# First version of a three-layer attention recommender: hand-synchronised five-engine pipeline with looped embedding gathers, folded query-key products and a DNN tail

A Trainium2 kernel in raw Bass, reviewed for correctness before it was run.

## The reference

~~~python
import numpy as np
import jax
import jax.numpy as jnp
def _softmax(x, axis=-1):
    return jax.nn.softmax(x, axis=axis)
def _gelu(x):
    return jax.nn.gelu(x, approximate=True)
def _silu(x):
    return jax.nn.silu(x)
def _sigmoid(x):
    return jax.nn.sigmoid(x)
def _layernorm(x, axis=-1, eps=1e-05):
    m = jnp.mean(x, axis=axis, keepdims=True)
    v = jnp.var(x, axis=axis, keepdims=True)
    return (x - m) / jnp.sqrt(v + eps)
def _scatter_add(tgt, idx, src, axis=0):
    return tgt.at[idx].add(src)
def _segment_sum(src, seg, n):
    return jax.ops.segment_sum(src, seg, n)
kernel_name = 'mk_rec_standalone_d1_rec_r8_655b7a'
def setup_inputs(seed: int=0):
    np.random.seed(seed)
    _w = jnp.asarray
    def _rec_inputs():
        import jax
        import jax.numpy as jnp
        _rk = jax.random.key(seed)
        r_x = jax.random.randint(jax.random.fold_in(_rk, 1), (2048, 24), 0, 1000, jnp.int32)
        return r_x
    r_x = _rec_inputs()
    def _L0_rec_setup():
        import jax, jax.numpy as jnp
        import numpy as np
        FIELD_DIMS = [1000] * 24
        OFFSETS = np.concatenate([[0], np.cumsum(FIELD_DIMS)[:-1]]).astype(np.int64)
        NUM_FIELDS = len(FIELD_DIMS)
        EMBED_DIM = 128
        N_ATT_LAYERS = 3
        N_HEADS = 2
        key = jax.random.key(seed)
        ks = jax.random.split(key, 10)
        B = 2048
        F, E = (NUM_FIELDS, EMBED_DIM)
        D = F * E
        x = jax.random.randint(ks[0], (B, F), 0, 1000, dtype=jnp.int64)
        emb_table = jax.random.normal(ks[1], (sum(FIELD_DIMS), E), jnp.float32) * 0.05
        Wq = jax.random.normal(ks[2], (N_ATT_LAYERS, E, E), jnp.float32) * (1.0 / np.sqrt(E))
        Wk = jax.random.normal(ks[3], (N_ATT_LAYERS, E, E), jnp.float32) * (1.0 / np.sqrt(E))
        Wv = jax.random.normal(ks[4], (N_ATT_LAYERS, E, E), jnp.float32) * (1.0 / np.sqrt(E))
        final_w = jax.random.normal(ks[5], (D, 1), jnp.float32) * 0.0001
        W1 = jax.random.normal(ks[6], (D, 32), jnp.float32) * (1.0 / np.sqrt(D))
        b1 = jnp.zeros((32,), jnp.float32)
        W2 = jax.random.normal(ks[7], (32, 32), jnp.float32) * (1.0 / np.sqrt(32))
        b2 = jnp.zeros((32,), jnp.float32)
        W3 = jax.random.normal(ks[8], (32, 1), jnp.float32) * (1.0 / np.sqrt(32))
        b3 = jnp.zeros((1,), jnp.float32)
        return dict(x=x, emb_table=emb_table, Wq=Wq, Wk=Wk, Wv=Wv, final_w=final_w, W1=W1, b1=b1, W2=W2, b2=b2, W3=W3, b3=b3)
    _L0_rec_all = _L0_rec_setup()
    _L0_rec_in = {k: v for k, v in _L0_rec_all.items() if k in ('emb_table', 'Wq', 'Wk', 'Wv', 'final_w', 'W1', 'b1', 'W2', 'b2', 'W3', 'b3')}
    del _L0_rec_all
    return {'r_x': r_x, 'L0_rec_emb_table': _L0_rec_in['emb_table'], 'L0_rec_Wq': _L0_rec_in['Wq'], 'L0_rec_Wk': _L0_rec_in['Wk'], 'L0_rec_Wv': _L0_rec_in['Wv'], 'L0_rec_final_w': _L0_rec_in['final_w'], 'L0_rec_W1': _L0_rec_in['W1'], 'L0_rec_b1': _L0_rec_in['b1'], 'L0_rec_W2': _L0_rec_in['W2'], 'L0_rec_b2': _L0_rec_in['b2'], 'L0_rec_W3': _L0_rec_in['W3'], 'L0_rec_b3': _L0_rec_in['b3']}
def reference(r_x, L0_rec_emb_table, L0_rec_Wq, L0_rec_Wk, L0_rec_Wv, L0_rec_final_w, L0_rec_W1, L0_rec_b1, L0_rec_W2, L0_rec_b2, L0_rec_W3, L0_rec_b3):
    import jax
    import jax.numpy as jnp
    def _L0_rec_ref(x, emb_table, Wq, Wk, Wv, final_w, W1, b1, W2, b2, W3, b3):
        import jax, jax.numpy as jnp
        import numpy as np
        FIELD_DIMS = [1000] * 24
        OFFSETS = np.concatenate([[0], np.cumsum(FIELD_DIMS)[:-1]]).astype(np.int64)
        NUM_FIELDS = len(FIELD_DIMS)
        EMBED_DIM = 128
        N_ATT_LAYERS = 3
        N_HEADS = 2
        B, F = x.shape
        E, H = (EMBED_DIM, N_HEADS)
        dh = E // H
        ids = x + jnp.asarray(OFFSETS)
        e = emb_table[ids]
        att = e
        for l in range(N_ATT_LAYERS):
            Q = (att @ Wq[l]).reshape(B, F, H, dh)
            K = (att @ Wk[l]).reshape(B, F, H, dh)
            V = (att @ Wv[l]).reshape(B, F, H, dh)
            scores = jnp.einsum('bfhd,bghd->bhfg', Q, K)
            probs = jax.nn.softmax(scores, axis=-1)
            out = jnp.einsum('bhfg,bghd->bfhd', probs, V).reshape(B, F, E)
            att = out + att
        att_out = att.reshape(B, F * E) @ final_w
        d = e.reshape(B, F * E)
        h = jax.nn.relu(d @ W1 + b1)
        h = jax.nn.relu(h @ W2 + b2)
        dnn_out = jax.nn.sigmoid(h @ W3 + b3)
        return jax.nn.sigmoid(att_out + dnn_out)
    y = _L0_rec_ref(r_x, L0_rec_emb_table, L0_rec_Wq, L0_rec_Wk, L0_rec_Wv, L0_rec_final_w, L0_rec_W1, L0_rec_b1, L0_rec_W2, L0_rec_b2, L0_rec_W3, L0_rec_b3)
    return y
_drawn_inputs = setup_inputs
def setup_inputs(seed=0):
    import zlib
    import numpy as np
    out = dict(_drawn_inputs(seed))
    spreads = {'L0_rec_b1': (0.0, 0.8), 'L0_rec_b2': (0.0, 0.8)}
    factors = {'L0_rec_emb_table': 8.0,
     'L0_rec_Wq': 8.0,
     'L0_rec_Wk': 8.0,
     'L0_rec_Wv': 8.0,
     'L0_rec_final_w': 8.0,
     'L0_rec_W1': 8.0,
     'L0_rec_W2': 8.0,
     'L0_rec_W3': 8.0}
    for name, (base, spread) in spreads.items():
        noise = np.random.default_rng([zlib.crc32(name.encode()), seed]).standard_normal(out[name].shape)
        drawn = base * np.exp(spread * noise) if base else spread * noise
        out[name] = jnp.asarray(drawn.astype(out[name].dtype))
    for name, factor in factors.items():
        out[name] = (out[name] * factor).astype(out[name].dtype)
    return out
~~~

## The kernel

A first version; none has passed the check yet.

The kernel runs the whole recommender in one launch. It gathers embeddings in 32 iterations of 64 batch rows, transposes them to put the embedding on the partitions, and pushes 12 jobs (three layers, four stages) per iteration through a software pipeline over TensorE, ScalarE and VectorE. Wq and Wk are folded per head into one matrix, so scores need one projection. Probabilities are transposed in 32x32 blocks and placed block-diagonally so that one matmul serves four batch rows. The first DNN layer accumulates in four PSUM quadrants beside the attention work, and a short tail finishes both branches.

~~~python
import concourse.bass as bass
from concourse import mybir
from contextlib import ExitStack
def attention_recommender_kernel(
    nc: bass.Bass,
    x: bass.AP,
    emb_table: bass.AP,
    Wq: bass.AP,
    Wk: bass.AP,
    Wv: bass.AP,
    final_w: bass.AP,
    W1: bass.AP,
    b1: bass.AP,
    W2: bass.AP,
    b2: bass.AP,
    W3: bass.AP,
    b3: bass.AP,
    consts: bass.AP,
    out: bass.AP,
):
    fp32 = mybir.dt.float32
    i32 = mybir.dt.int32
    ALU = mybir.AluOpType
    ACT = mybir.ActivationFunctionType
    AX = mybir.AxisListType
    B, F = x.shape
    E = emb_table.shape[1]
    L = Wq.shape[0]
    HID = W1.shape[1]
    H = 2
    DH = E // H
    P = 128
    Q = 32
    QB = P // Q
    SB = 16
    T = SB // QB
    NS = 4
    ITB = NS * SB
    NI = B // ITB
    JOBS = L * NS
    LAST = NI - 1
    ROWS = SB * F
    GPS = ROWS // P
    NG = B * F // P
    PREP = JOBS - NS
    DNN0 = 4
    DNN_SLOTS = 3
    FM = F // QB
    CH = 512
    x_rows = x.rearrange("b f -> (b f)").rearrange("(c n p) -> n c p", c=NG // P, p=P)
    w1_v = W1.rearrange("(f e) h -> e f h", f=F)
    fw_v = final_w.rearrange("(f e) o -> f (e o)", f=F)
    ctx = ExitStack()
    with ctx:
        def sb(name, shape, dt=fp32):
            return ctx.enter_context(nc.sbuf_tensor(name, shape, dt))
        def pb(name, shape):
            return ctx.enter_context(nc.psum_tensor(name, shape, fp32))
        def sem(name):
            return ctx.enter_context(nc.semaphore(name))
        cst = sb("cst", [P, P + HID + 3])
        ident = cst[:, 0:P]
        fold = cst[:, P:P + HID]
        field_base = cst[:, P + HID:P + HID + 3]
        wq_sb = sb("wq_sb", [P, L, E])
        wk_sb = sb("wk_sb", [P, L, E])
        wv_sb = sb("wv_sb", [P, L, E])
        wqT = sb("wqT", [P, L, E])
        wkT = sb("wkT", [P, L, E])
        mT = sb("mT", [P, L, H, E])
        w1_sb = sb("w1_sb", [P, F, HID])
        fw_rows = sb("fw_rows", [F, E])
        fwT = sb("fwT", [P, F])
        b1_sb = sb("b1_sb", [HID, 1])
        b2_sb = sb("b2_sb", [HID, 1])
        b3_sb = sb("b3_sb", [1, 1])
        w2_sb = sb("w2_sb", [HID, HID])
        w3_sb = sb("w3_sb", [HID, 1])
        ones = sb("ones", [P, 1])
        x_int = sb("x_int", [P, NG // P, P], i32)
        x_f = sb("x_f", [P, NG // P, P])
        ids = sb("ids", [P, NG], i32)
        ids_now = sb("ids_now", [P, NS * GPS], i32)
        rows = sb("rows", [P, NS * GPS, E])
        eT = sb("eT", [P, NS, SB, Q])
        attT = sb("attT", [P, NS, SB, Q])
        keys = sb("keys", [P, H, SB, F])
        values = sb("values", [P, 3, T, E])
        centred = sb("centred", [P, 2, T * H, F])
        probs = sb("probs", [P, 2, T * H, Q])
        probsT = sb("probsT", [P, 2, T * H, Q])
        blocks = sb("blocks", [P, 3, T * H, QB, F])
        row_max = sb("row_max", [P, T * H])
        row_sum = sb("row_sum", [P, T * H])
        row_inv = sb("row_inv", [P, T * H])
        weighted = sb("weighted", [P, SB, F])
        att_part = sb("att_part", [P, B])
        h1_part = sb("h1_part", [P, B])
        h1 = sb("h1", [HID, B])
        h2 = sb("h2", [HID, B])
        dnn = sb("dnn", [1, B])
        logit = sb("logit", [1, B])
        y = sb("y", [1, B])
        keys_ps = pb("keys_ps", [P, H, 512])
        values_ps = pb("values_ps", [P, T, E])
        scores_ps = pb("scores_ps", [P, 2, 512])
        out_ps = pb("out_ps", [P, 512])
        turn_ps = pb("turn_ps", [P, 512])
        dnn_ps = pb("dnn_ps", [P, 512])
        loaded = sem("loaded")
        x_loaded = sem("x_loaded")
        cst_loaded = sem("cst_loaded")
        zeroed = sem("zeroed")
        x_float = sem("x_float")
        x_turned = sem("x_turned")
        ids_ready = sem("ids_ready")
        w_turned = sem("w_turned")
        w_copied = sem("w_copied")
        m_done = sem("m_done")
        m_copied = sem("m_copied")
        ids_copied = sem("ids_copied")
        gathered = [sem(f"gathered{s}") for s in range(NS)]
        rows_turned = sem("rows_turned")
        e_copied = sem("e_copied")
        keys_done = sem("keys_done")
        keys_copied = sem("keys_copied")
        values_done = sem("values_done")
        values_copied = sem("values_copied")
        scores_done = sem("scores_done")
        maxed = sem("maxed")
        centred_done = sem("centred_done")
        exp_done = sem("exp_done")
        summed = sem("summed")
        inverted = sem("inverted")
        normed = sem("normed")
        probs_turned = sem("probs_turned")
        blocks_done = sem("blocks_done")
        out_done = sem("out_done")
        att_done = sem("att_done")
        weighted_done = sem("weighted_done")
        part_done = sem("part_done")
        dnn_done = sem("dnn_done")
        dnn_copied = sem("dnn_copied")
        tail_pe = sem("tail_pe")
        h1_done = sem("h1_done")
        h2_done = sem("h2_done")
        sig_done = sem("sig_done")
        logit_done = sem("logit_done")
        y_done = sem("y_done")
        stored = sem("stored")
        N_ZEROED = 6
        block = ctx.enter_context(nc.Block())
        @block.sync
        def _(sp):
            sp.dma_start(x_int[:], x_rows).then_inc(x_loaded, 16)
            sp.dma_start(cst[:], consts).then_inc(cst_loaded, 16)
            sp.dma_start(wq_sb[:], Wq.rearrange("l e n -> e l n")).then_inc(loaded, 16)
            sp.dma_start(wk_sb[:], Wk.rearrange("l e n -> e l n")).then_inc(loaded, 16)
            sp.dma_start(fw_rows[:], fw_v).then_inc(loaded, 16)
            sp.dma_start(wv_sb[:], Wv.rearrange("l e n -> e l n")).then_inc(loaded, 16)
            sp.dma_start(w1_sb[:], w1_v).then_inc(loaded, 16)
            sp.dma_start(w2_sb[:], W2).then_inc(loaded, 16)
            sp.dma_start(w3_sb[:], W3).then_inc(loaded, 16)
            sp.dma_start(b1_sb[:], b1[:, None]).then_inc(loaded, 16)
            sp.dma_start(b2_sb[:], b2[:, None]).then_inc(loaded, 16)
            sp.dma_start(b3_sb[:], b3[:, None]).then_inc(loaded, 16)
            sp.wait_ge(y_done, B // CH)
            sp.dma_start(out.rearrange("b o -> o b"), y[:]).then_inc(stored, 16)
            sp.wait_ge(stored, 16)
        N_LOADED = 16 * 10
        @block.gpsimd
        def _(pool):
            def gather_iteration(i, first):
                if not first:
                    pool.wait_ge(gathered[NS - 1], 16 * GPS * i)
                nc.gpsimd.tensor_copy(ids_now[:], ids[:, bass.ds(i * (NS * GPS), NS * GPS)]).then_inc(ids_copied, 1)
                pool.wait_ge(ids_copied, i + 1)
                for s in range(NS):
                    if not first:
                        pool.wait_ge(rows_turned, (i - 1) * NS + s + 1)
                    for k in range(GPS):
                        nc.gpsimd.indirect_dma_start(
                            out=rows[:, s * GPS + k, :], out_offset=None, in_=emb_table,
                            in_offset=bass.IndirectOffsetOnAxis(ap=ids_now[:, s * GPS + k:s * GPS + k + 1], axis=0),
                        ).then_inc(gathered[s], 16)
            nc.gpsimd.memset(blocks[:], 0.0).then_inc(zeroed, 1)
            nc.gpsimd.memset(ones[:], 1.0).then_inc(zeroed, 1)
            pool.wait_ge(ids_ready, NG // P)
            gather_iteration(0, True)
            with pool.Fori(1, NI) as i:
                gather_iteration(i, False)
        @block.tensor
        def _(pe):
            def turn_rows(i, s):
                n = i * NS + s
                pe.wait_ge(gathered[s], (i + 1) * (16 * GPS))
                pe.wait_ge(e_copied, n + 1)
                for k in range(GPS):
                    last = nc.tensor.transpose(turn_ps[:, k * P:(k + 1) * P], rows[:, s * GPS + k, :], ident)
                last.then_inc(rows_turned, 1)
            def slot(i, c, first=False, drain=False):
                k = i * JOBS + c
                if not (first and c < 1) and c - 1 < JOBS:
                    b = (c - 1) % JOBS
                    src = eT if b < NS else attT
                    st = b % NS
                    pe.wait_ge(keys_copied, k)
                    if not (first and c < 3):
                        pe.wait_ge(centred_done, k - 2)
                    for m in range(SB):
                        q, t = m % QB, m // QB
                        last = nc.tensor.matmul(
                            scores_ps[q * Q:(q + 1) * Q, b % 2, t * H * F:(t + 1) * H * F].rearrange(
                                "p (h g) -> p h g", h=H),
                            src[:, st, m, :], keys[:, :, m, :], start=True, stop=True)
                    last.then_inc(scores_done, 1)
                if not drain:
                    lay, st = c // NS, c % NS
                    src = eT if lay == 0 else attT
                    if lay == 0:
                        pe.wait_ge(e_copied, i * NS + st + 2)
                    else:
                        pe.wait_ge(att_done, k - NS + 1)
                    for h in range(H):
                        last = nc.tensor.matmul(
                            keys_ps[:, h, 0:ROWS].rearrange("p (b f) -> p b f", b=SB),
                            mT[:, lay, h, :], src[:, st, :, 0:F], start=True, stop=True)
                    last.then_inc(keys_done, 1)
                if not (first and c < 3):
                    b = (c - 3) % JOBS
                    pe.wait_ge(blocks_done, k - 2)
                    pe.wait_ge(values_copied, k - 2)
                    if not (first and c < 4):
                        pe.wait_ge(att_done, k - 3)
                    for t in range(T):
                        for h in range(H):
                            last = nc.tensor.matmul(
                                out_ps[h * DH:(h + 1) * DH, t * QB * F:(t + 1) * QB * F],
                                values[:, b % 3, t, h * DH:(h + 1) * DH],
                                blocks[:, b % 3, t * H + h, :, :], start=True, stop=True)
                    last.then_inc(out_done, 1)
                if not drain:
                    if not (first and c < 1):
                        pe.wait_ge(values_copied, k)
                    for t in range(T):
                        last = nc.tensor.matmul(
                            values_ps[:, t, :], src[:, st, t * QB:(t + 1) * QB, :].rearrange("p b f -> p (b f)"),
                            wv_sb[:, lay, :], start=True, stop=True)
                    last.then_inc(values_done, 1)
                if not drain and DNN0 <= c < DNN0 + DNN_SLOTS:
                    if c == DNN0 and not first:
                        pe.wait_ge(dnn_copied, i)
                    step = FM // DNN_SLOTS
                    for m in range((c - DNN0) * step, (c - DNN0 + 1) * step):
                        for q in range(QB):
                            f = m * QB + q
                            last = nc.tensor.matmul(
                                dnn_ps[q * Q:(q + 1) * Q, 0:ITB], w1_sb[:, f, :],
                                eT[:, :, :, f], start=(m == 0), stop=(m == FM - 1))
                    if c == DNN0 + DNN_SLOTS - 1:
                        last.then_inc(dnn_done, 1)
            pe.wait_ge(cst_loaded, 16)
            for c in range(NG // P):
                pe.wait_ge(x_float, c + 1)
                if c:
                    pe.wait_ge(ids_ready, c)
                nc.tensor.transpose(turn_ps[:, 0:P], x_f[:, c, :], ident).then_inc(x_turned, 1)
            pe.wait_ge(loaded, N_LOADED)
            for lay in range(L):
                if lay:
                    pe.wait_ge(w_copied, lay)
                nc.tensor.transpose(out_ps[:, 0:P], wq_sb[:, lay, :], ident)
                nc.tensor.transpose(out_ps[:, P:2 * P], wk_sb[:, lay, :], ident).then_inc(w_turned, 1)
                pe.wait_ge(w_copied, lay + 1)
                if lay:
                    pe.wait_ge(m_copied, lay)
                for h in range(H):
                    last = nc.tensor.matmul(keys_ps[:, h, 0:E], wkT[h * DH:(h + 1) * DH, lay, :],
                                            wqT[h * DH:(h + 1) * DH, lay, :], start=True, stop=True)
                last.then_inc(m_done, 1)
            pe.wait_ge(ids_ready, NG // P)
            nc.tensor.transpose(turn_ps[:, 0:F], fw_rows[:, :], ident[0:F, 0:F]).then_inc(m_done, 1)
            pe.wait_ge(m_copied, L)
            pe.wait_ge(zeroed, N_ZEROED)
            for s in range(NS):
                turn_rows(0, s)
            for c in range(JOBS):
                slot(0, c, first=True)
                if c >= PREP:
                    turn_rows(1, c - PREP)
            with pe.Fori(1, LAST) as i:
                for c in range(JOBS):
                    slot(i, c)
                    if c >= PREP:
                        turn_rows(i + 1, c - PREP)
            for c in range(JOBS):
                slot(LAST, c)
            for c in range(JOBS, JOBS + 3):
                slot(LAST, c, drain=True)
            pe.wait_ge(dnn_copied, NI)
            pe.wait_ge(part_done, NI * NS)
            for c in range(B // CH):
                col = slice(c * CH, (c + 1) * CH)
                if c:
                    pe.wait_ge(y_done, c)
                nc.tensor.matmul(keys_ps[0:HID, 0, :], fold, h1_part[:, col], start=True, stop=True)
                nc.tensor.matmul(out_ps[0:1, :], ones[:], att_part[:, col], start=True, stop=True).then_inc(tail_pe, 1)
                pe.wait_ge(h1_done, c + 1)
                nc.tensor.matmul(keys_ps[0:HID, 1, :], w2_sb[:], h1[:, col], start=True, stop=True).then_inc(tail_pe, 1)
                pe.wait_ge(h2_done, c + 1)
                nc.tensor.matmul(turn_ps[0:1, :], w3_sb[:], h2[:, col], start=True, stop=True).then_inc(tail_pe, 1)
        @block.scalar
        def _(act):
            def copy_rows(i, s, first):
                act.wait_ge(rows_turned, i * NS + s + 1)
                if not first:
                    act.wait_ge(dnn_done, i)
                    act.wait_ge(att_done, (i - 1) * JOBS + s + 1)
                nc.scalar.copy(eT[:, s, :, 0:F],
                               turn_ps[:, 0:ROWS].rearrange("p (b f) -> p b f", b=SB)).then_inc(e_copied, 1)
            def slot(i, c, first=False, drain=False):
                k = i * JOBS + c
                if not (first and c < 1) and c - 1 < JOBS:
                    b = (c - 1) % JOBS
                    act.wait_ge(values_done, k)
                    if not (first and c < 4):
                        act.wait_ge(out_done, k - 3)
                    nc.scalar.copy(values[:, b % 3, :, :], values_ps[:, :, :]).then_inc(values_copied, 1)
                if not (first and c < 2) and c - 2 < JOBS:
                    b = (c - 2) % JOBS
                    act.wait_ge(probs_turned, k - 1)
                    if not (first and c < 5):
                        act.wait_ge(out_done, k - 4)
                    for q in range(QB):
                        p = slice(q * Q, (q + 1) * Q)
                        last = nc.scalar.copy(blocks[p, b % 3, :, q, :], probsT[p, b % 2, :, 0:F])
                    last.then_inc(blocks_done, 1)
                if not (first and c < 1) and c - 1 < JOBS:
                    b = (c - 1) % JOBS
                    act.wait_ge(centred_done, k)
                    if not (first and c < 3):
                        act.wait_ge(probs_turned, k - 2)
                    nc.scalar.activation(probs[:, b % 2, :, 0:F], centred[:, b % 2, :, :],
                                         ACT.Exp).then_inc(exp_done, 1)
                if not drain:
                    act.wait_ge(keys_done, k + 1)
                    if not (first and c < 1):
                        act.wait_ge(scores_done, k)
                    nc.scalar.copy(keys[:].rearrange("p h b f -> p h (b f)"), keys_ps[:, :, 0:ROWS]).then_inc(keys_copied, 1)
                if not drain and c == DNN0 + DNN_SLOTS:
                    act.wait_ge(dnn_done, i + 1)
                    nc.scalar.copy(h1_part[:, bass.ds(i * ITB, ITB)], dnn_ps[:, 0:ITB]).then_inc(dnn_copied, 1)
            for lay in range(L):
                act.wait_ge(w_turned, lay + 1)
                nc.scalar.copy(wqT[:, lay, :], out_ps[:, 0:P])
                nc.scalar.copy(wkT[:, lay, :], out_ps[:, P:2 * P]).then_inc(w_copied, 1)
                act.wait_ge(m_done, lay + 1)
                nc.scalar.copy(mT[:, lay, :, :], keys_ps[:, :, 0:E]).then_inc(m_copied, 1)
            act.wait_ge(m_done, L + 1)
            nc.scalar.copy(fwT[:], turn_ps[:, 0:F]).then_inc(e_copied, 1)
            act.wait_ge(zeroed, N_ZEROED)
            for s in range(NS):
                copy_rows(0, s, True)
            for c in range(JOBS):
                slot(0, c, first=True)
                if c >= PREP:
                    copy_rows(1, c - PREP, False)
            with act.Fori(1, LAST) as i:
                for c in range(JOBS):
                    slot(i, c)
                    if c >= PREP:
                        copy_rows(i + 1, c - PREP, False)
            for c in range(JOBS):
                slot(LAST, c)
            for c in range(JOBS, JOBS + 3):
                slot(LAST, c, drain=True)
            for c in range(B // CH):
                col = slice(c * CH, (c + 1) * CH)
                act.wait_ge(tail_pe, 3 * c + 1)
                nc.scalar.activation(h1[:, col], keys_ps[0:HID, 0, :], ACT.Relu, bias=b1_sb[:]).then_inc(h1_done, 1)
                act.wait_ge(tail_pe, 3 * c + 2)
                nc.scalar.activation(h2[:, col], keys_ps[0:HID, 1, :], ACT.Relu, bias=b2_sb[:]).then_inc(h2_done, 1)
                act.wait_ge(tail_pe, 3 * c + 3)
                nc.scalar.activation(dnn[:, col], turn_ps[0:1, :], ACT.Sigmoid, bias=b3_sb[:]).then_inc(sig_done, 1)
                act.wait_ge(logit_done, c + 1)
                nc.scalar.activation(y[:, col], logit[:, col], ACT.Sigmoid).then_inc(y_done, 1)
        @block.vector
        def _(dve):
            def slot(i, c, first=False):
                k = i * JOBS + c
                if not (first and c < 1) and c - 1 < JOBS:
                    b = (c - 1) % JOBS
                    sc = scores_ps[:, b % 2, 0:T * H * F].rearrange("p (a g) -> p a g", g=F)
                    dve.wait_ge(scores_done, k)
                    nc.vector.reduce_max(row_max[:], sc, axis=AX.X).then_inc(maxed, 1)
                    dve.wait_ge(maxed, k)
                    if not (first and c < 3):
                        dve.wait_ge(exp_done, k - 2)
                    nc.vector.tensor_tensor(centred[:, b % 2, :, :], sc,
                                            row_max[:].unsqueeze(2).to_broadcast([P, T * H, F]),
                                            ALU.subtract).then_inc(centred_done, 1)
                    dve.wait_ge(exp_done, k)
                    nc.vector.reduce_sum(row_sum[:], probs[:, b % 2, :, 0:F], axis=AX.X).then_inc(summed, 1)
                    dve.wait_ge(summed, k)
                    nc.vector.reciprocal(row_inv[:], row_sum[:]).then_inc(inverted, 1)
                    dve.wait_ge(inverted, k)
                    nc.vector.tensor_tensor(probs[:, b % 2, :, 0:F], probs[:, b % 2, :, 0:F],
                                            row_inv[:].unsqueeze(2).to_broadcast([P, T * H, F]),
                                            ALU.mult).then_inc(normed, 1)
                    dve.wait_ge(normed, k)
                    if not (first and c < 3):
                        dve.wait_ge(blocks_done, k - 2)
                    nc.vector.transpose(probsT[:, b % 2, :, :].rearrange("p a g -> p (a g)"),
                                        probs[:, b % 2, :, :].rearrange("p a g -> p (a g)")).then_inc(probs_turned, 1)
                if not (first and c < 3):
                    b = (c - 3) % JOBS
                    lay, st = b // NS, b % NS
                    src = eT if lay == 0 else attT
                    dve.wait_ge(out_done, k - 2)
                    nc.vector.tensor_tensor(attT[:, st, :, 0:F],
                                            out_ps[:, 0:ROWS].rearrange("p (b f) -> p b f", b=SB),
                                            src[:, st, :, 0:F], ALU.add).then_inc(att_done, 1)
                    if lay == L - 1:
                        n = (i if c >= 3 else i - 1) * NS + st
                        dve.wait_ge(att_done, k - 2)
                        nc.vector.tensor_tensor(weighted[:], attT[:, st, :, 0:F],
                                                fwT[:].unsqueeze(1).to_broadcast([P, SB, F]),
                                                ALU.mult).then_inc(weighted_done, 1)
                        dve.wait_ge(weighted_done, n + 1)
                        nc.vector.reduce_sum(att_part[:, bass.ds(n * SB, SB)], weighted[:], axis=AX.X).then_inc(part_done, 1)
            nc.vector.memset(eT[:], 0.0).then_inc(zeroed, 1)
            nc.vector.memset(attT[:], 0.0).then_inc(zeroed, 1)
            nc.vector.memset(probs[:], 0.0).then_inc(zeroed, 1)
            nc.vector.memset(probsT[:], 0.0).then_inc(zeroed, 1)
            dve.wait_ge(x_loaded, 16)
            for c in range(NG // P):
                nc.vector.tensor_copy(x_f[:, c, :], x_int[:, c, :]).then_inc(x_float, 1)
            dve.wait_ge(cst_loaded, 16)
            for c in range(NG // P):
                dve.wait_ge(x_turned, c + 1)
                for r in range(3):
                    first_col = (r - c * P) % 3
                    last = nc.vector.tensor_scalar(ids[:, c * P + first_col:(c + 1) * P:3],
                                                   turn_ps[:, first_col:P:3],
                                                   field_base[:, r:r + 1], None, ALU.add)
                last.then_inc(ids_ready, 1)
            dve.wait_ge(zeroed, N_ZEROED)
            dve.wait_ge(e_copied, 1)
            for c in range(JOBS):
                slot(0, c, first=True)
            with dve.Fori(1, LAST) as i:
                for c in range(JOBS):
                    slot(i, c)
            for c in range(JOBS + 3):
                slot(LAST, c)
            for c in range(B // CH):
                col = slice(c * CH, (c + 1) * CH)
                dve.wait_ge(sig_done, c + 1)
                nc.vector.tensor_tensor(logit[:, col], out_ps[0:1, :], dnn[:, col], ALU.add).then_inc(logit_done, 1)
_INS = ['r_x', 'L0_rec_emb_table', 'L0_rec_Wq', 'L0_rec_Wk', 'L0_rec_Wv', 'L0_rec_final_w', 'L0_rec_W1',
        'L0_rec_b1', 'L0_rec_W2', 'L0_rec_b2', 'L0_rec_W3', 'L0_rec_b3']
def _constants(np):
    P, HID, F, DIM = 128, 32, 24, 1000
    ident = np.eye(P, dtype=np.float32)
    fold = np.tile(np.eye(HID, dtype=np.float32), (P // HID, 1))
    p = np.arange(P)
    base = np.stack([((P * n + p) % F) * DIM for n in range(3)], axis=1).astype(np.float32)
    return np.ascontiguousarray(np.concatenate([ident, fold, base], axis=1))
def kernel(**inputs):
    import numpy as _np
    import concourse.bacc as _bacc
    from concourse import mybir as _mybir
    from concourse.bass_utils import run_bass_kernel_spmd as _run
    nc = _bacc.Bacc("TRN2", target_bir_lowering=False, num_devices=1)
    arrays, args = {}, []
    for name in _INS:
        a = _np.ascontiguousarray(inputs[name])
        arrays[f"in_{name}_dram"] = a
        args.append(nc.dram_tensor(f"in_{name}_dram", a.shape, _mybir.dt.from_np(a.dtype), kind="ExternalInput").ap())
    consts = _constants(_np)
    arrays["consts_dram"] = consts
    args.append(nc.dram_tensor("consts_dram", consts.shape, _mybir.dt.float32, kind="ExternalInput").ap())
    args.append(nc.dram_tensor("out_0_dram", (2048, 1), _mybir.dt.float32, kind="ExternalOutput").ap())
    attention_recommender_kernel(nc, *args)
    r = _run(nc, [arrays], core_ids=[0])
    return r.results[0]["out_0_dram"]
~~~

## The check

The check is the build for the chip, then a run in the instruction-level simulator with its race detector on. The run must end, and the outputs must be finite and agree with the reference within bounds. The ways it can end:

A. it passes
B. a data race: two accesses to the same memory (SBUF, PSUM or DRAM) that nothing orders, a PSUM bank conflict among them
C. a semaphore race: a wait that different increments can meet, or an increment or clear that is not ordered with a wait and can change what the wait sees
D. deadlock or hang: instructions wait on each other for ever, whether the build finds the cycle, the simulator stops, or the run times out
E. NaN or inf turns up in an output or on the way
F. wrong values: finite, but they differ from the reference by more than the check allows
G. a read of memory that was never written or still holds another tile's data, or an access out of bounds
H. the build refuses the kernel: no space, an operand or instruction that the hardware rules do not allow, or a check of the builder such as low-precision accumulation
I. the chip stops the program with an error

## The review, before the run

The riskiest places come first. `k = i*JOBS + c`, and jobs are counted from 0.

**`ids_now`, Pool and the gather DMAs.** Each iteration overwrites the single buffer `ids_now`, and twelve indirect DMAs then take their row indices from it. The only guard on the overwrite is `pool.wait_ge(gathered[NS - 1], 16 * GPS * i)`. That covers the three stage-3 gathers of iteration i-1. The nine gathers on `gathered[0..2]` are not waited for.

No other path closes this. The `rows_turned` waits passed in iteration i-1 concern `turn_rows(i-2, s)`, so they say nothing about gathers of i-1. For i=1 there are no such waits at all.

The order therefore rests on the queue finishing in issue order. The Trainium skill's page "DMA: Bandwidth & Descriptors" denies that guarantee: a later DMA's completion does not imply an earlier one's. If index reads belong to the DMA, the `tensor_copy` into `ids_now` races with columns 0 to 8. If Pool reads the indices while generating descriptors, or the detector treats the queue as FIFO, it passes. This place deserves the least trust.

**`rows`.** Gather (i, s) waits `rows_turned >= (i-1)*NS+s+1`. That follows PE's wait for all 48 counts, so each `gathered[s]` has only its own three DMAs in flight. Safe.

**PSUM.** The tensors take 2+1+2+1+1+1 = 8 banks.
- `scores_ps`: the two halves are separate banks. Job k-1 waits `centred_done >= k-2`, so job k-3 has been read.
- `keys_ps`: `keys_copied >= k` precedes the next write.
- `values_ps`: `values_copied >= k` does the same.
- `out_ps`: `att_done >= k-3` covers job k-4.
- `turn_ps`: `e_copied >= n+1` counts the `fwT` copy plus n row copies.
- `dnn_ps`: `dnn_copied >= i`. Its four open groups lie in different 32-partition quadrants, so one start does not clear another's written bits.

**SBUF rings.** 12 is divisible by 2 and by 3, so `b % 2` and `b % 3` stay consistent across iterations.
- `values`: overwriting job k-4 waits `out_done >= k-3`.
- `blocks`: overwriting job k-5 waits `out_done >= k-4`.
- `probs`, `centred` and `probsT`: each waits for job k-3's reader.
- `eT`: refilled in slots 8 to 11 after `dnn_done` and that stage's residual add.
- `weighted`: each rewrite follows an `att_done` wait on an instruction later than the previous `reduce_sum`.

VectorE's own read-after-write steps all have waits (`maxed`, `summed`, `inverted`, `normed` among them).

**Progress.** PE slot k needs ACT slot k-1 and the first step of ACT slot k. That step needs only PE slot k-1. DVE slot k needs PE's scores and ACT's exp of slot k. No cycle appears. Drain slots 12 to 14 finish jobs 381 to 383. `turn_rows` and the gathers both end at iteration 31.

**Counts.** Ten loads give 160, six memsets give 6, and `part_done` reaches 128. ScalarE's biases are ordered through PE's `loaded` wait.

**Layout.** 128 mod 24 = 8, so the field pattern repeats every three groups and `(r - c*P) % 3` selects the right columns. `mT[e',e]` is the sum of Wk[e',d]·Wq[e,d], which the keys matmul needs. Padding rows of `eT`, `attT`, `probs` and `blocks` are zeroed before use, so no unwritten bytes are read. SBUF use is about 123 KiB per partition.

**Operand shapes.** The attention-output and DNN matmuls pair a 2-D output with a 3-D moving operand: 96 against 4x24, and 64 against 4x16. Element counts agree, but a strict shape check could object.

**Numerics.** Everything is fp32. The inputs scaled by 8 give score spreads of roughly 80, 5e3 and 3e5 over the layers. Softmax is nearly one-hot, so a few near-ties may flip under rounding. The max is subtracted before Exp and each row sum is at least about 1, so no NaN is expected.

Chances: A 0.32, B 0.43, C 0.03, D 0.03, E 0.02, F 0.08, G 0.02, H 0.06, I 0.01.

Forecast: B

## The result

The version passed the check.

## Why

The run ended, the outputs were within bounds and the race detector reported nothing, so the simulator found none of the orderings below too weak. No run with a part left out is shown; every slip named here is not run.

**`ids_now`.** Two lines protect it. `pool.wait_ge(ids_copied, i + 1)` puts the gathers after the copy. `pool.wait_ge(gathered[NS - 1], 16 * GPS * i)` puts the next copy after the three stage-3 gathers, which are issued last.

The review asked what covers the nine earlier gathers. The Trainium skill, page "DMA: Bandwidth & Descriptors", gives part of an answer. Pool's DMAs have their descriptors computed by Q7 cores, and all 16 engines post the increment whatever the shape. Each post lands only after that engine's earlier writes. If the Q7 cores read the indices while building descriptors, in issue order, then full counts from the last gathers leave no earlier index read pending.

The same wait on `gathered[0]` would prove nothing about stages 1 to 3, and a copy could replace indices still needed. Whether the detector places the index read at issue, or treats the queue as ordered, is not settled.

**`rows` and `turn_ps`.** The gather for (i, s) waits `rows_turned >= (i-1)*NS+s+1`, so the previous trip's transposes of that stage have finished. In `turn_rows`, `pe.wait_ge(e_copied, n + 1)` counts the `fwT` copy plus n earlier row copies. With n instead of n+1, PE could overwrite `turn_ps` while ScalarE still read it.

**Pipeline depth against `NS`.** In a slot k of the second or third layer, PE waits `att_done >= k - NS + 1`, which is k-3 with `NS = 4`, before its key projection. It issues the output matmuls of job k-3 only afterwards. The wait needs job k-4, whose matmuls PE issued in slot k-1, so it can be met. With `NS = 3` it would need job k-3, whose matmuls stand later in the same slot, and PE would wait on itself.

**Rings.** `b % 2` and `b % 3` carry across trips because `JOBS` is 12. `values` for job k-1 waits `out_done >= k-3`, so job k-4 has been consumed. `blocks` for job k-2 waits `out_done >= k-4`, which covers job k-5. A ring of five would break at the trip boundary, since 12 is not a multiple of five.

**`dnn_ps`.** Four accumulations stay open across three slots in one bank. `dnn_ps[q * Q:(q + 1) * Q, 0:ITB]` gives each its own 32-partition quadrant, so no start clears another group's written bits. On the chip, two groups in one quadrant, each with its own start, would lose a partial sum.

**Padding.** The memsets zero columns 24 to 31 of `eT`, `attT` and `probs`, and the off-diagonal parts of `blocks`. Nothing later writes those places with a nonzero value. PE waits `zeroed >= 6` before using them. Without the `blocks` memset, and with `N_ZEROED` lowered to match, the matmul would read unwritten bytes.

**Numerics.** Folding Wq and Wk reassociates the products, and third-layer scores have an estimated spread of about 3e5, where one fp32 step is about 0.03. The result agreed, so any flipped near-ties stayed inside the bounds. The margin is not shown.

## On a chip

The Trainium skill, page "ScalarE: Activation LUTs", measures Exp off by up to 165 ULP on trn2 for inputs in [1,2), and nothing shown says whether the simulator models that error. When the chip reads the gather indices relative to the next write of `ids_now` is likewise untested; the argument for it rests on page statements and on issue order, not on a chip run.

## The review in hindsight

The forecast was B, at 0.43 against 0.32 for A. The step that went wrong is: "denies that guarantee: a later DMA's completion does not imply an earlier one's."

The page's example concerns HWDGE, where a DMA that uses one engine has the other 15 increments written by the sequencer. These gathers are issued by `nc.gpsimd.indirect_dma_start`, and there all 16 engines post the increment, each behind that engine's earlier writes. The review carried the HWDGE case over without checking the issuing engine.

It also left open "If index reads belong to the DMA". Descriptors for Pool's DMAs are computed on the Q7 cores, which suggests that each index is consumed before the row it names is moved. Reading the engine name in the call and the choice of `NS - 1`, the stage issued last, would have lowered the chance of B.

The review itself named two conditions under which the version would pass; which of them held is not shown. Its remaining closures, on the PSUM banks, the rings, the counts and progress, agree with the result. Its doubt about 2-D outputs paired with 3-D moving operands was settled by the build.

## What to carry to other kernels

Before calling a wait on the last DMA of a batch too weak, check which engine issues the batch. On HWDGE a later transfer may use few engines and says little about an earlier one, while on the Pool queue all 16 engines post the increment behind their own earlier writes. This is a point to check when judging such a wait, not a substitute for waiting on each DMA's own full count. In a rotating pipeline, compare the dependency distance with the stage skew, and check that the job count per trip is a multiple of every ring depth.
